# A change to a kernel

A Trainium2 kernel in raw Bass. Each change is traced through the code before it is run; then its result is given, and at the end why.

## The inputs

From the reference program:

~~~python
kernel_name = 'mk_decoder_postln_d1_seqx_r4_5d1401'
~~~

The reference program's inputs, by name, type and shape:

~~~text
x: float32 [32, 112, 256]
ctx_1024: float32 [32, 375, 256]
L0_attn_Wq: float32 [256, 256]
L0_attn_bq: float32 [256]
L0_attn_Wk: float32 [256, 256]
L0_attn_bk: float32 [256]
L0_attn_Wv: float32 [256, 256]
L0_attn_bv: float32 [256]
L0_attn_Wo: float32 [256, 256]
L0_attn_bo: float32 [256]
L0_xattn_in_proj_weight: float32 [768, 256]
L0_xattn_in_proj_bias: float32 [768]
L0_xattn_out_proj_weight: float32 [256, 256]
L0_xattn_out_proj_bias: float32 [256]
L0_xattn_lambda_q1: float32 [8]
L0_xattn_lambda_k1: float32 [8]
L0_xattn_lambda_q2: float32 [8]
L0_xattn_lambda_k2: float32 [8]
L0_ffn_gate_w: float32 [8, 256]
L0_ffn_w1: float32 [8, 1024, 256]
L0_ffn_w2: float32 [8, 256, 1024]
L0_ffn_w3: float32 [8, 1024, 256]
~~~

## The kernel

This version passes the check below. Parts that the changes do not touch are left out, as marked.

~~~python
from contextlib import ExitStack
import concourse.bass as bass
from concourse import mybir
F32 = mybir.dt.float32
F16 = mybir.dt.float16
I32 = mybir.dt.int32
ACT = mybir.ActivationFunctionType
ALU = mybir.AluOpType
AX = mybir.AxisListType
B, T, D = 32, 112, 256
S, SC = 375, 125
H, DH = 16, 16
KD = D // 128
NT = B * T
EXP, FF = 8, 1024
# ... lines 16 to 18 left out
VROW = H * VW
TERMS = 3
STACK = TERMS * 32
PAIRS = H // 2
WSCALE = 64.0
WCOLS = 2 * KD * FF + FF // 128 * D
CUTS = B // EXP
CUT = WCOLS // CUTS
class Phase:
    def __init__(self, nc, ctx, name):
        self.nc, self.ctx, self.name, self.semaphores = nc, ctx, name, []
        ctx.callback(self.close)
# ... lines 31 to 33 left out
    def sb(self, name, shape, dt):
        return self.ctx.enter_context(self.nc.sbuf_tensor(f"{self.name}_{name}", shape, dt))
    def ps(self, name, shape, dt=F32):
        return self.ctx.enter_context(self.nc.psum_tensor(f"{self.name}_{name}", shape, dt))
    def sem(self, name):
        self.semaphores.append(self.nc.alloc_semaphore(f"{self.name}_{name}"))
        return self.semaphores[-1]
    def sems(self, name, n):
        return [self.sem(f"{name}{i}") for i in range(n)]
# ... lines 43 to 54 left out
    def count(self, per, lag=0, off=None):
# ... lines 56 to 60 left out
def wait_alone(eng, sem, value, holds):
    eng.wait_ge(*holds)
    wait(eng, sem, value)
def wait(eng, sem, value):
    if not isinstance(value, int) or value > 0:
        eng.wait_ge(sem, value)
def pipeline(eng, body, count, unroll, first, lead, lag):
    for c in range(-lead, count + lag):
# ... lines 69 to 74 stand in the diff
V_TILES = 4
PX_GROUPS_AT = ((0, 1), (2, 3), (4, 5), (6, 7))
PC_GROUPS_AT = ((0,), (1,), (2, 3), (4, 5))
def groups_before(n):
    u, r = divmod(n, 4)
    return 26 * u + (8 + 6 * (r - 1) if r else 0)
def turned_before(n):
    u, r = divmod(n, 4)
    return 10 * u + (4 + 2 * (r - 1) if r else 0)
def halves_stored(n):
    if n < 0:
        return 0
    u, r = divmod(n, 4)
    return (96 * u + (64 if r == 0 else 96)) if r % 2 == 0 else (64 * u + (32 if r == 1 else 64))
def values_stored(n):
    u, r = divmod(n, 4)
    return 16 * (u + (1 if r == 2 else 0)) if r % 2 == 0 else 16 * (2 * u + (1 if r == 1 else 2))
# ... lines 92 to 104 stand in the diff
    parts = 4
    step_at = {"turn": (1, -4), "row0": (1, 1), "heads": (2, -2), "query": (2, -4), "out0": (3, -1), "proj": (3, -2)}
    names = list(step_at)
    on = lambda b: 0 <= b < B
    is_px = lambda n: n % 4 == 0
    with ExitStack() as ctx:
        ph = Phase(nc, ctx, "front")
        w = ph.sb("w", [128, 6, KD, D], F32)
        w_hi = ph.sb("w_hi", [128, 6, KD, D], F16)
        w_lo = ph.sb("w_lo", [128, 6, KD, D], F16)
# ... lines 115 to 119 left out
        src = ph.sb("src", [128, 2, KD, PC_W], F32)
        src_hi = ph.sb("src_hi", [128, 2, KD, PC_W], F16)
        src_lo = ph.sb("src_lo", [128, 2, KD, PC_W], F16)
        t_hi = ph.sb("t_hi", [128, 2, 4, PC_W], F16)
        t_lo = ph.sb("t_lo", [128, 2, 4, PC_W], F16)
        v = ph.sb("v", [SC, 2, V_TILES, VROW], F32)
        val = ph.sb("val", [T, 2, CHUNK, VROW + 16], F32)
        kst = ph.sb("kst", [STACK + 1, 2, PAIRS, PX_W], F16)
        qst = ph.sb("qst", [STACK + 1, 2, 2, PAIRS, PX_W], F16)
        mx = ph.sb("mx", [T, nb, H], F32)
        neg_mx = ph.sb("neg_mx", [H, nb, T], F16)
# ... lines 131 to 143 left out
        y_hi = ph.sb("y_hi", [128, nb, KD, T], F16)
        y_lo = ph.sb("y_lo", [128, nb, KD, T], F16)
        q_hi = ph.sb("q_hi", [128, nb, KD, T], F16)
        q_lo = ph.sb("q_lo", [128, nb, KD, T], F16)
        bank_max = ph.ps("bank_max", [128, 512])
        bank_score = [ph.ps(f"bank_score{i}", [128, 512]) for i in range(2)]
# ... lines 150 to 153 left out
        w_hi_ready, w_ready, consts_loaded, ident_ready, zeros_ready, ones_ready = (ph.sem(s) for s in (
            "w_hi_ready", "w_ready", "consts_loaded", "ident_ready", "zeros_ready", "ones_ready"))
        early_zeros, early_ones, early_loaded = (ph.sem(s) for s in ("early_zeros", "early_ones", "early_loaded"))
        src_loaded, halves_out, values_out = ph.sems("src_loaded", 2), ph.sems("halves_out", 2), ph.sems("values_out", 2)
        src_hi_ready, src_ready, group_full, t_hi_ready, group_read = (ph.sem(s) for s in (
            "src_hi_ready", "src_ready", "group_full", "t_hi_ready", "group_read"))
        stack_loaded = ph.sems("stack_loaded", 2)
        row_loaded, x_loaded, x_stored, side_stored = (ph.sems(s, nb) for s in (
            "row_loaded", "x_loaded", "x_stored", "side_stored"))
        max_full, max_read, scores_full, probs_ready, probs_used, out_read = (ph.sem(s) for s in (
            "max_full", "max_read", "scores_full", "probs_ready", "probs_used", "out_read"))
        full = {n: ph.sem(f"full_{n}") for n in names}
        read = {n: ph.sem(f"read_{n}") for n in names}
        recip_ready, stats_ready, mv_ready, x_bias_ready, small_ready, y_ready, y_hi_ready, q_hi_ready = (
            ph.sem(s) for s in ("recip_ready", "stats_ready", "mv_ready", "x_bias_ready", "small_ready", "y_ready",
# ... lines 169 to 174 left out
        v_out = cross_v.rearrange("(c j p) n -> p c j n", j=V_TILES, p=SC)
# ... lines 176 to 181 left out
        with nc.Block() as block:
            @block.sync
            def _(sp):
                def load_src(n):
# ... lines 186 to 188 left out
                    where = px_src[:, :, bass.ts(n // 4, PX_W)] if is_px(n) else pc_src[:, :, bass.ts(pc_item(n), PC_W)]
                    sp.dma_start(src[:, n % 2, :, 0:width(n)], where).then_inc(src_loaded[n % 2], 16)
# ... lines 191 to 208 left out
                def store_turned(n, i):
                    s = n % 2
                    wait(sp, group_read, groups_before(n) + KD * (i + 1))
                    for half, tile in enumerate((t_hi, t_lo)):
                        if is_px(n):
                            where = (stack_q, stack_k)[i][n // 4, half].rearrange("(m p) n -> p m n", p=128)
                        else:
                            where = cross_k[half].rearrange("(m p) n -> p m n", p=128)[:, :, bass.ts(pc_item(n), PC_W)]
# ... lines 217 to 221 left out
                def load_stacks(n):
# ... lines 223 to 227 left out
                    wait(sp, scores_full, parts * (4 * u - 4))
                    for term, half in enumerate((0, 1, 0)):
                        sp.dma_start(kst[32 * term:32 * term + 32, s],
                                     stack_q[u, half].rearrange("(q g) n -> q g n", g=PAIRS)).then_inc(stack_loaded[s], 16)
                    for term, half in enumerate((0, 0, 1)):
                        for i in range(2):
                            row = 32 * term + 16 * i
                            sp.dma_start(qst[row:row + 16, s, i],
                                         stack_k[u, half].rearrange("(q g) n -> q g n", g=PAIRS)[16 * i:16 * i + 16]
                                         ).then_inc(stack_loaded[s], 16)
                for c in range(-4, B + 4):
# ... lines 239 to 241 left out
                    if on(c + 3):
                        b = c + 3
                        wait(sp, x_bias_ready, b - nb + 1)
                        sp.dma_start(x_in[:, b % nb], a["x"][bass.ts(b, T), :]).then_inc(x_loaded[b % nb], 16)
                    load_stacks(n - 1)
                    if on(c + 1):
                        b = c + 1
                        at = slice((b % CHUNK) * T, (b % CHUNK + 1) * T)
                        wait(sp, read["row0"], b + 1)
                        sp.dma_start(qst[STACK:STACK + 1, (b // CHUNK) % 2, :, :, at].rearrange("o u g t -> o (u g) t"),
                                     neg_mx[:, b % nb]).then_inc(row_loaded[b % nb], 16)
                    if 0 <= n < ITEMS:
                        store_turned(n, 0)
                    if on(c - 3):
                        b = c - 3
                        wait(sp, y_ready, b + 1)
                        sp.dma_start(x1[bass.ts(b, T), 0:D], y[:, b % nb]).then_inc(x_stored[b % nb], 16)
                    if on(c - 4):
                        b = c - 4
                        wait(sp, read["query"], b + 1)
                        for half, tile in enumerate((q_hi, q_lo)):
                            sp.dma_start(cross_q[half].rearrange("(m p) n -> p m n", p=128)[:, :, bass.ts(b, T)],
                                         tile[:, b % nb]).then_inc(side_stored[b % nb], 16)
                    if 0 <= n < ITEMS and is_px(n):
                        store_turned(n, 1)
                    if c == B:
                        for p in range(2):
# ... lines 269 to 274 stand in the diff
                    sp.wait_ge(halves_out[p], halves_stored(ITEMS - 2 + p))
                    sp.wait_ge(values_out[p], values_stored(ITEMS - 2 + p))
                for p in range(nb):
# ... lines 278 to 284 stand in the diff
                    if not 0 <= n < ITEMS:
                        return
                    s, cols = n % 2, slice(0, width(n))
                    wait(pool, src_loaded[s], 16 * (n // 2 + 1))
                    wait(pool, group_full, groups_before(n - 1) if n else 0)
                    pool.tensor_copy(src_hi[:, s, :, cols], src[:, s, :, cols]).then_inc(src_hi_ready, 1)
                    wait(pool, src_hi_ready, n + 1)
                    pool.tensor_tensor(src_lo[:, s, :, cols], src[:, s, :, cols], src_hi[:, s, :, cols],
# ... lines 293 to 297 left out
                pool.memset(kst[STACK:STACK + 1], 1.0).then_inc(ones_ready, 1)
                pool.wait_ge(ones_ready, 3)
                for i, constant in enumerate((-0.5, EPS, -1.0)):
                    pool.memset(power[:, i:i + 1], constant).then_inc(ident_ready, 1)
                pool.memset(ident[:], 0.0).then_inc(ident_ready, 1)
                pool.wait_ge(ident_ready, 4)
# ... lines 304 to 310 stand in the diff
                    if on(c):
                        p = c % nb
                        wait(pool, x_loaded[p], 16 * (c // nb + 1))
                        wait(pool, read["proj"], c - nb + 1)
                        pool.tensor_tensor(x_bias[:, p], x_in[:, p], b_out[:], ALU.add).then_inc(x_bias_ready, 1)
                    if on(c - 3):
# ... lines 317 to 328 left out
            def _(act):
# ... lines 330 to 341 left out
                for c in range(-4, B + 4):
                    n = c + 4
                    for e in range(parts):
                        if e == 1 and on(c - 1):
                            b = c - 1
                            wait(act, probs_used, parts * (b + 1))
                            wait(act, full["out0"], b - 1)
                            nc.scalar.activation(outs[:, b % 2], bank_out[:, 0:4 * T], ACT.Copy).then_inc(out_read, 1)
                        if on(c):
                            k = parts * c + e
                            wait(act, scores_full, k + 1)
                            wait(act, probs_used, k - 3)
                            nc.scalar.activation(probs[:, k % 4], bank_score[e % 2][0:T, 0:4 * T], ACT.Exp,
                                                 scale=SELF_SCALE).then_inc(probs_ready, 1)
# ... lines 356 to 369 left out
                        if e == 1 and on(c + 1):
                            b = c + 1
                            wait(act, full["row0"], b + 1)
                            wait(act, row_loaded[b % nb], 16 * (b // nb))
                            nc.scalar.activation(neg_mx[:, b % nb], bank_of("row0")[0:H, 0:T], ACT.Copy, scale=-1.0).then_inc(read["row0"], 1)
# ... lines 375 to 391 left out
            def _(dve):
                nc.vector.memset(qst[:], 0.0).then_inc(zeros_ready, 1)
                nc.vector.memset(cqst[:], 0.0).then_inc(early_zeros, 1)
# ... lines 395 to 399 left out
                def evacuate(n, j):
# ... lines 401 to 413 left out
                    if is_px(n):
                        u = n // 4
                        wait(dve, probs_used, parts * (4 * u - 4))
                        rows, out, i = T, val[:, u % 2, tile, 0:VROW], 0
                    else:
                        wait(dve, values_out[s], values_stored(n) - 16)
                        rows, out, i = SC, v[:, s, tile], 1
                    nc.vector.tensor_tensor(out.rearrange("p (h w) -> p h w", w=VW)[:, :, 0:DH],
                                            bank[0:rows, 0:D].rearrange("p (h w) -> p h w", w=DH),
                                            bias_v[0:rows, i].rearrange("p (h w) -> p h w", w=DH), ALU.add).then_inc(group_read, 1)
                for c in range(-4, B + 4):
                    n = c + 4
                    for e in range(parts):
                        if e == 1 and on(c - 3):
                            wait(dve, stats_ready, c - 2)
                        if on(c + lead):
                            b = c + lead
                            wait(dve, max_full, parts * b + e + 1)
                            nc.vector.tensor_reduce(mx[:, b % nb].rearrange("p (u g) -> p u g", u=2)[:, :, 2 * e:2 * e + 2],
                                                    bank_max[0:T, 0:4 * T].rearrange("p (u g t) -> p u g t", u=2, t=T),
                                                    AX.X, ALU.max).then_inc(max_read, 1)
# ... lines 435 to 472 left out
            def _(pe):
                pe.wait_ge(ident_ready, 5)
                def project(n, j):
# ... lines 476 to 488 left out
                    for at, (kd, wt, xt) in enumerate(terms):
# ... lines 490 to 493 left out
                        else:
                            rows = T if is_px(n) else SC
                            at_row = (j - turned) * rows
                            last = nc.tensor.matmul(bank[0:rows, 0:D], xt[:, s, kd, at_row:at_row + rows], wt[:, i, kd, :], **flags)
                    last.then_inc(group_full, 1)
                def scores(b, e):
                    s, cols = (b // CHUNK) % 2, slice((b % CHUNK) * T, (b % CHUNK + 1) * T)
                    if e == 0:
                        wait(pe, row_loaded[b % nb], 16 * (b // nb + 1))
                    wait(pe, probs_ready, parts * b + e - 1)
                    for at in range(2):
                        g = 2 * e + at
                        last = nc.tensor.matmul(bank_score[e % 2][0:T, at * 2 * T:(at + 1) * 2 * T], kst[:, s, g, cols],
                                                qst[:, s, :, g, cols], start=True, stop=True)
                    last.then_inc(scores_full, 1)
                def maxima(b, e):
                    s, cols = (b // CHUNK) % 2, slice((b % CHUNK) * T, (b % CHUNK + 1) * T)
                    if e == 0:
                        wait(pe, stack_loaded[s], 144 * (b // CHUNK // 2 + 1))
                    wait(pe, max_read, parts * b + e)
                    for u in range(2):
                        for at in range(2):
                            g = 2 * e + at
                            last = nc.tensor.matmul(bank_max[0:T, (2 * u + at) * T:(2 * u + at + 1) * T],
                                                    qst[0:STACK, s, u, g, cols], kst[0:STACK, s, g, cols], start=True, stop=True)
                    last.then_inc(max_full, 1)
                def weigh(b, e):
                    u, tile = divmod(b, CHUNK)
# ... lines 522 to 525 left out
                    wait(pe, probs_ready, k + 1)
# ... lines 527 to 530 left out
                    last.then_inc(probs_used, 1)
                def step(c, name):
# ... lines 533 to 540 left out
                    if name == "row0":
                        wait(pe, max_read, parts * (b + 1))
                        last = nc.tensor.transpose(bank[0:H, 0:T], mx[:, p], ident[0:T, 0:T])
                    elif name == "out0":
# ... lines 545 to 547 left out
                    elif name == "heads":
# ... lines 549 to 551 left out
                    elif name == "proj":
# ... lines 553 to 555 left out
                    elif name == "turn":
# ... lines 557 to 559 left out
                    elif name == "query":
# ... lines 561 to 567 left out
                for c in range(-4, B + 4):
# ... lines 569 to 572 left out
                    for e in range(parts):
                        todo = groups_at(n, e)
                        if on(c):
                            scores(c, e)
                        if on(c + lead):
                            maxima(c + lead, e)
# ... lines 579 to 588 left out
ROW = D + 4
CAP = NT + 256
BLOCK = 256
BT = BLOCK // 128
BLOCKS = (2 * NT + EXP * (BLOCK - 1)) // BLOCK
FC = FF // 128
DUMMY = EXP * CAP
# ... lines 596 to 598 left out
UNITS = 2 * H
GROUPS, CHUNKS = UNITS // 4, S // SC
PARTS = GROUPS * CHUNKS
CROSS_SCALE = 1.0 / (DH // 2) ** 0.5
STEP_AT = {"score": (0, -2), "row1": (3, 0), "out1": (7, -1), "heads": (11, -1), "proj": (13, -1),
           "row0": (15, 1), "out0": (18, 0), "turn": (22, -1)}
READ_AT = {"score": (1, -2), "row1": (4, 0), "out1": (8, -1), "heads": (12, -1), "proj": (14, -1),
# ... lines 606 to 618 left out
    for n, (lo, hi) in enumerate(ROUTE_GROUPS):
        start = lo + 2 * (c - hi - 2)
        if c >= hi + 2 and start < hi:
            return n, range(start, min(start + 2, hi))
    return None, ()
def cross(nc, a, cross_k, cross_q, cross_v, x1, w_halves, routed, rows, table_i, table_f, w, kst, qst):
    nb = CROSS_RING
# ... lines 626 to 632 stand in the diff
        w_out = ph.sb("w_out", [128, KD, D], F32)
        b_out = ph.sb("b_out", [T, D], F32)
        val = ph.sb("val", [SC, nb, CHUNKS * VROW + 16], F32)
        mx = ph.sb("mx", [T, nb, UNITS], F32)
        neg_mx = ph.sb("neg_mx", [16, nb, 2, T], F16)
        probs = ph.sb("probs", [SC, PROBS, 4 * T], F32)
        outs = ph.sb("outs", [128, 2, 4 * T], F32)
# ... lines 640 to 654 left out
        ew_half = ph.sb("ew_half", [128, 2, CUT], F16)
        y_t = ph.sb("y_t", [128, nb, KD, T], F32)
        score = ph.sb("score", [T, B, EXP], F32)
# ... lines 658 to 662 left out
        both = ph.sb("both", [T, B, EXP], F16)
        slot_i = ph.sb("slot_i", [T, 2, B], I32)
# ... lines 665 to 668 left out
        earlier = ph.sb("earlier", [T, T], F16)
        ones = ph.sb("ones", [T, 128], F16)
# ... lines 671 to 679 left out
        tb = {n: ph.sb(n, [128, BLOCKS], F32) for n in ("first", "used", "off", "off2", "row", "wexp")}
# ... lines 681 to 685 left out
        coef = ph.sb("coef", [T, 8, 2], F32)
        bank_max = [ph.ps(f"bank_max{i}", [128, 2, 512]) for i in range(2)]
        bank_score = [ph.ps(f"bank_score{i}", [128, 512]) for i in range(2)]
        bank_out = ph.ps("bank_out", [128, 512])
        bank = ph.ps("bank_step", [128, 512])
        consts_loaded, consts_ready, ident_ready, stacks_ready, lam_ready, lam_prod_ready = (ph.sem(s) for s in (
# ... lines 692 to 699 stand in the diff
        recip_ready, weight_ready, heads_ready, stats_ready, mv_ready, x_bias_ready, small_ready, y_ready = (
            ph.sem(s) for s in ("recip_ready", "weight_ready", "heads_ready", "stats_ready", "mv_ready",
                                "x_bias_ready", "small_ready", "y_ready"))
        ew_loaded, ew_stored, ew_big_ready, ew_hi_ready, ew_ready = (ph.sem(s) for s in (
            "ew_loaded", "ew_stored", "ew_big_ready", "ew_hi_ready", "ew_ready"))
        route_consts, route_ops, gap_ready, ex_ready, both_ready, rank_full, rank_read, slots_ready, scattered = (
            ph.sem(s) for s in ("route_consts", "route_ops", "gap_ready", "ex_ready", "both_ready", "rank_full", "rank_read",
                                "slots_ready", "scattered"))
        table_ops, pad_ready, padding_ready, padded, w_first = (ph.sem(s) for s in (
            "table_ops", "pad_ready", "padding_ready", "padded", "w_first"))
# ... lines 710 to 716 stand in the diff
            @block.sync
            def _(sp):
                sp.dma_start(w_out[:], a["xo_t"].rearrange("(k p) n -> p k n", p=128)).then_inc(consts_loaded, 16)
                sp.dma_start(b_out[:], a["xbo"][None, :].to_broadcast([T, D])).then_inc(consts_loaded, 16)
                sp.dma_start(gate_w[:], a["gate_t"].rearrange("(k p) n -> p k n", p=128)).then_inc(consts_loaded, 16)
                for i in range(4):
                    sp.dma_start(lam_in[:, i], a[f"lambda{i}"][None, :].to_broadcast([T, DH // 2])).then_inc(consts_loaded, 16)
                sp.wait_ge(stacks_ready, 1)
                def load(b):
                    p = b % nb
                    wait(sp, scores_full, PARTS * (b - nb + 1))
                    wait(sp, probs_used, PARTS * (b - nb + 1))
                    if b >= 2:
                        load_cross(sp, b, cross_k, cross_q, kst, qst, loaded[p])
                    sp.dma_start(val[:, p, 0:CHUNKS * VROW].rearrange("p (c n) -> p c n", c=CHUNKS),
                                 cross_v.rearrange("(b c p) n -> p b c n", c=CHUNKS, p=SC)[:, b]).then_inc(val_loaded[p], 16)
                    wait(sp, x_bias_ready, b - nb + 1)
                    sp.dma_start(x_in[:, p], x1[bass.ts(b, T), :]).then_inc(x_loaded[p], 16)
# ... lines 735 to 742 stand in the diff
                    if on(c + lead + 1):
                        load(c + lead + 1)
                    if on(c + 1):
                        row(c + 1, 0)
                    if c == B:
                        wait(sp, ew_stored, 16 * CUTS)
# ... lines 749 to 752 left out
                for e in range(EXP):
                    at = sp.value_load(pad_row[0:1, e:e + 1], min_val=0, max_val=DUMMY - BLOCK)
                    sp.dma_start(routed[bass.ds(at, BLOCK), :].rearrange("(p j) n -> p j n", j=BT), pad[:]).then_inc(padded, 16)
# ... lines 756 to 759 left out
            def _(pool):
                pool.dma_start(ew[:], a["experts"][0]).then_inc(ew_loaded, 16)
                pool.memset(val[:, :, CHUNKS * VROW:], 0.0).then_inc(stacks_ready, 1)
# ... lines 763 to 775 left out
                pool.iota(rows[:, :, D:D + 1], pattern=[[T, B], [0, 1]], base=0, channel_multiplier=1, **small_numbers).then_inc(route_consts, 1)
# ... lines 777 to 789 left out
                def scatter(n, b):
                    wait(pool, slots_ready, n + 1)
                    for k in range(2):
                        pool.indirect_dma_start(routed[:, :], bass.IndirectOffsetOnAxis(ap=slot_i[:, k, b:b + 1], axis=0),
                                                rows[:, b, :], None).then_inc(scattered, 16)
                def split_weights(b):
                    wait(pool, ew_loaded, 16 * (b + 1))
                    wait(pool, ew_stored, 16 * b)
                    for i in range(pieces):
                        cols = slice(i * piece, (i + 1) * piece)
# ... lines 800 to 832 left out
                pool.wait_ge(ew_stored, 16 * B)
                pool.wait_ge(scattered, 32 * B)
            @block.scalar
            def _(act):
# ... lines 837 to 839 left out
                def half_out(b, h):
                    wait(act, probs_used, PARTS * b + (h + 1) * PARTS // 2)
                    wait(act, full[f"out{h}"], b)
                    nc.scalar.activation(outs[:, h], bank_out[:, 0:4 * T], ACT.Copy).then_inc(out_read[h], 1)
                def step_read(b, name):
                    p = b % nb
# ... lines 846 to 852 stand in the diff
                        nc.scalar.activation(heads_t[:, p], bank[:, 0:KD * T].rearrange("p (k t) -> p k t", k=KD),
                                             ACT.Copy).then_inc(read[name], 1)
                    elif name == "turn":
                        wait(act, full["score"], b - nb + 1)
                        nc.scalar.activation(y_t[:, p], bank[:, 0:KD * T].rearrange("p (k t) -> p k t", k=KD),
                                             ACT.Copy).then_inc(read[name], 1)
                    elif name == "score":
                        nc.scalar.activation(score[:, b], bank[0:T, 0:EXP], ACT.Copy).then_inc(read[name], 1)
                for c in range(first, last):
                    for e in range(PARTS):
                        if on(c):
                            n = PARTS * c + e
                            wait(act, scores_full, n + 1)
                            wait(act, probs_used, n + 1 - PROBS)
                            nc.scalar.activation(probs[:, e % PROBS], bank_score[e % 2][0:SC, 0:4 * T], ACT.Exp,
                                                 scale=CROSS_SCALE).then_inc(probs_ready, 1)
# ... lines 869 to 871 left out
                        if e == NORMALISE_AT and on(c - 1):
# ... lines 873 to 875 left out
                            nc.scalar.activation(rows[:, b, 0:D], r[:, p], ACT.Identity, scale=small[:, p, 1:2],
                                                 bias=small[:, p, 3:4]).then_inc(y_ready, 1)
                        for name in ("row1", "heads", "row0", "turn", "score"):
# ... lines 879 to 888 left out
            def _(dve):
# ... lines 890 to 905 left out
                def normalise(b, h):
                    p = b % nb
                    name = f"out{h}"
                    us = slice(16 * h, 16 * h + 16)
# ... lines 910 to 926 left out
                def route(n, at):
# ... lines 928 to 930 left out
                    s = score[:, lo:hi]
# ... lines 932 to 935 left out
                    if at == 2:
                        wait(dve, read["score"], hi)
# ... lines 938 to 940 left out
                    elif at == 3:
# ... lines 942 to 944 left out
                    elif at == 4:
                        after(3)
                        tt(pick[:, 0:size], equal[:, 0:size], of_expert(prio[:]), ALU.mult).then_inc(route_ops, 1)
                    elif at == 5:
                        after(4)
                        reduce(top[:, 0:size], pick[:, 0:size], AX.X, ALU.max).then_inc(route_ops, 1)
                    elif at == 6:
                        after(5)
                        tt(onehot[:, 0, 0:size], pick[:, 0:size], of_batch(top[:, 0:size]), ALU.is_equal).then_inc(route_ops, 1)
                    elif at == 7:
# ... lines 955 to 957 left out
                    elif at == 8:
                        after(7)
                        reduce(best[:, 1, 0:size], second[:, 0:size], AX.X, ALU.max).then_inc(route_ops, 1)
                    elif at == 9:
# ... lines 962 to 964 left out
                    elif at == 10:
                        after(9)
                        tt(pick[:, 0:size], equal[:, 0:size], of_expert(prio[:]), ALU.mult).then_inc(route_ops, 1)
                    elif at == 11:
                        after(10)
                        reduce(top[:, 0:size], pick[:, 0:size], AX.X, ALU.max).then_inc(route_ops, 1)
                    elif at == 12:
                        after(11)
                        tt(onehot[:, 1, 0:size], pick[:, 0:size], of_batch(top[:, 0:size]), ALU.is_equal).then_inc(route_ops, 1)
                    elif at == 13:
                        after(12)
                        tt(both[:, lo:hi], onehot[:, 0, 0:size], onehot[:, 1, 0:size], ALU.add).then_inc(both_ready, 1)
                    elif at == 14:
                        nc.vector.scalar_tensor_tensor(out=absv[:, 0:size], in0=s, scalar=-1.0, in1=s,
                                                       op0=ALU.mult, op1=ALU.max).then_inc(route_ops, 1)
                    elif at == 15:
# ... lines 981 to 983 left out
                    elif at == 16:
# ... lines 985 to 988 left out
                    elif at == 17:
# ... lines 990 to 992 left out
                    elif at == 18:
                        after(17)
                        reduce(den[:, :, 0:size], picked[:, :, 0:size], AX.X, ALU.add).then_inc(route_ops, 1)
                    elif at == 19:
                        after(18)
                        for i in range(2):
                            nc.vector.reciprocal(rows[:, lo:hi, D + 2 + i], den[:, i, 0:size]).then_inc(route_ops, 1)
                    elif at == 20:
                        tt(named[:, 0:size], onehot[:, 0, 0:size], of_expert(expert[:]), ALU.mult).then_inc(route_ops, 1)
                    elif at == 21:
                        after(21)
                        reduce(rows[:, lo:hi, D + 1], named[:, 0:size], AX.X, ALU.add).then_inc(route_ops, 1)
                    elif at == PARTS + 5:
# ... lines 1006 to 1009 left out
                    elif at == PARTS + 6:
# ... lines 1011 to 1014 left out
                    elif at == PARTS + 7:
                        after(25)
                        reduce(slot[:, :, 0:size], pos[:, :, 0:size], AX.X, ALU.add).then_inc(route_ops, 1)
                    elif at == PARTS + 8:
                        after(26)
                        nc.vector.tensor_copy(slot_i[:, :, lo:hi], slot[:, :, 0:size]).then_inc(slots_ready, 1)
                for c in range(first, last):
                    for e in range(PARTS):
                        g, k = divmod(e, CHUNKS)
                        if e == AGGREGATE_AT and on(c - 1):
                            wait(dve, stats_ready, c)
                        if k != 1 and on(c + lead):
# ... lines 1027 to 1033 stand in the diff
                            nc.vector.bn_aggr(mv[:, p], stats[:, p]).then_inc(mv_ready, 1)
                        for h in range(2):
                            at, lag = READ_AT[f"out{h}"]
                            if at == e and on(c + lag):
                                normalise(c + lag, h)
                        if e == READ_AT["proj"][0] and on(c - 1):
                            b = c - 1
# ... lines 1041 to 1051 left out
                        if n is not None:
                            route(n, PARTS + e)
# ... lines 1054 to 1075 left out
                then(tt(tb["off2"][:], tb["off"][:], tb["used"][:], ALU.mult))
                then(v.scalar_tensor_tensor(out=tb["row"][:], in0=table_f[:, 0], scalar=float(CAP), in1=tb["off2"][:],
                                            op0=ALU.mult, op1=ALU.add))
                then(v.tensor_scalar(tb["wexp"][:], table_f[:, 0], float(EXP - 1), float(CUTS), ALU.min, ALU.mult))
                v.tensor_scalar(table_f[:, 1], block_no[:], float(BLOCK), None, ALU.mult)
                then(v.tensor_copy(table_i[:, 0], tb["row"][:]))
                then(v.tensor_copy(table_i[:, 1], tb["wexp"][:]))
# ... lines 1083 to 1108 stand in the diff
                    if g == 0:
                        wait(pe, val_loaded[p], 16 * (b // nb + 1))
                    if at == 0:
                        wait(pe, out_read[1 - h], b + h)
                    for k in range(CHUNKS):
                        e = g * CHUNKS + k
                        wait(pe, probs_ready, PARTS * b + e + 1)
                        for i in range(4):
                            col = k * VROW + (2 * g + i // 2) * VW
                            last = nc.tensor.matmul(bank_out[32 * i:32 * i + 32, at * T:(at + 1) * T],
                                                    val[:, p, col:col + 32], probs[:, e % PROBS, i * T:(i + 1) * T],
                                                    start=k == 0, stop=k == CHUNKS - 1)
                        last.then_inc(probs_used, 1)
                def step(c, name):
# ... lines 1123 to 1131 left out
                    if name in ("row0", "row1"):
                        h = int(name[-1])
                        wait(pe, max_read, 2 * GROUPS * b + GROUPS * (h + 1))
                        last = nc.tensor.transpose(bank[0:16, 0:T], mx[:, p, 16 * h:16 * h + 16], ident[0:T, 0:T])
                    elif name in ("out0", "out1"):
# ... lines 1137 to 1143 left out
                    elif name == "heads":
# ... lines 1145 to 1147 left out
                    elif name == "proj":
# ... lines 1149 to 1153 left out
                    elif name == "turn":
                        wait(pe, y_ready, b + 1)
                        for k in range(KD):
                            last = nc.tensor.transpose(bank[:, k * T:(k + 1) * T], rows[:, b, 128 * k:128 * k + 128], ident[0:T, 0:T])
                    elif name == "score":
# ... lines 1159 to 1162 left out
                def rank(n):
# ... lines 1164 to 1167 left out
                    wait(pe, read["row1"], min(hi + 3, B))
                    wait(pe, read["score"], min(hi + 1, B))
                    wait(pe, both_ready, n + 1)
                    flat = both[:, lo:hi].rearrange("p b e -> p (b e)")
                    nc.tensor.matmul(bank[0:T, 0:size * EXP], earlier[:], flat, start=True, stop=size == 1)
                    for back in range(1, size):
                        nc.tensor.matmul(bank[0:T, back * EXP:size * EXP], ones[:, 0:T], both[:, lo:hi - back].rearrange("p b e -> p (b e)"),
                                         start=False, stop=back == size - 1)
                    for i in range(size):
                        last = nc.tensor.matmul(bank[:, 256:256 + EXP], ones[:], both[:, lo + i], start=i == 0, stop=i == size - 1)
                    last.then_inc(rank_full, 1)
# ... lines 1179 to 1188 stand in the diff
                                weigh(b, before)
                        for name, (at, lag) in STEP_AT.items():
                            if at == e and on(c + lag):
                                step(c, name)
                        n = ended_group(c - 2)
                        if e == RANK_AT and n is not None:
                            rank(n)
def experts(nc, routed, weights, w, table_i, table_f, y_out):
    with ExitStack() as ctx:
        ph = Phase(nc, ctx, "experts")
        rows = ph.sb("rows", [128, 2, BT, ROW], F32)
        x_hi = ph.sb("x_hi", [128, 2, KD, BLOCK], F16)
        x_lo = ph.sb("x_lo", [128, 2, KD, BLOCK], F16)
        gated = ph.sb("gated", [128, 2, BLOCK], F32)
        hid = ph.sb("hid", [128, 2, BLOCK], F32)
        h_hi = ph.sb("h_hi", [128, 2, FC, BLOCK], F16)
        h_lo = ph.sb("h_lo", [128, 2, FC, BLOCK], F16)
# ... lines 1206 to 1218 left out
        ident_ready = ph.sem("ident_ready")
        w_loaded, rows_loaded, y_stored = ph.sems("w_loaded", 2), ph.sems("rows_loaded", 2), ph.sems("y_stored", 2)
        x_turned, x_hi_ready, x_ready, h_full, gated_ready, hid_ready, h_hi_ready, h_ready, y_full, y_ready = (
            ph.sem(n) for n in ("x_turned", "x_hi_ready", "x_ready", "h_full", "gated_ready", "hid_ready",
                                "h_hi_ready", "h_ready", "y_full", "y_ready"))
        meta, meta2, meta_done = (ph.sem(n) for n in ("meta", "meta2", "meta_done"))
        def cols(p, half, col, n):
            return w[:, p, col // CUT, half, col % CUT:col % CUT + n]
        w13 = lambda p, half, mat, k, f: cols(p, half, (mat * KD + k) * FF + f * 128, 128)
        w2 = lambda p, half, f: cols(p, half, 2 * KD * FF + f * D, D)
        with nc.Block() as block:
            @block.sync
            def _(sp):
                def body(s):
# ... lines 1233 to 1235 left out
                    row = sp.value_load(table_i[0:1, 0, bass.ds(j, 1)], min_val=0, max_val=DUMMY)
                    expert = sp.value_load(table_i[0:1, 1, bass.ds(j, 1)], min_val=0, max_val=CUTS * (EXP - 1))
                    wait(sp, x_turned, s.count(1, -1))
                    wait_alone(sp, meta_done, s.count(1, -1), (ident_ready, 2))
                    sp.dma_start(rows[:, p], routed[bass.ds(row, BLOCK), :].rearrange("(i p) n -> p i n", p=128)).then_inc(rows_loaded[p], 16)
# ... lines 1241 to 1243 left out
                    sp.dma_start(w[:, p].rearrange("p q h n -> p q (h n)"), weights[bass.ds(expert, CUTS)].rearrange("q p h n -> p q (h n)")).then_inc(w_loaded[p], 16)
                pipeline(sp, body, BLOCKS, 2, 3, 1, 0)
            @block.gpsimd
            def _(pool):
# ... lines 1248 to 1251 left out
                def body(s):
# ... lines 1253 to 1256 left out
                    for i in range(BT):
                        wait(pool, y_ready, s.count(BT, 0, i + 1))
                        pool.indirect_dma_start(y_out[:, :], bass.IndirectOffsetOnAxis(ap=dest_i[:, p, i:i + 1], axis=0),
# ... lines 1260 to 1264 left out
            def _(act):
# ... lines 1266 to 1275 left out
                def body(s):
# ... lines 1277 to 1293 left out
                    elif s.live(1):
# ... lines 1295 to 1297 left out
            def _(dve):
# ... lines 1299 to 1308 left out
                def destinations(s):
                    p, j = s.slot(), s.item()
                    col = lambda c: rows[:, p, :, D + c]
                    wait(dve, rows_loaded[p], s.uses() * 16)
                    wait(dve, y_stored[p], (s.uses() - 1) * (16 * BT))
                    nc.vector.tensor_tensor(first[:, p], col(1), table_f[:, 0, bass.ds(j, 1)].to_broadcast([128, BT]), ALU.is_equal).then_inc(meta, 1)
# ... lines 1315 to 1321 left out
                    nc.vector.scalar_tensor_tensor(out=spare[:, p], in0=col(1), scalar=0.0,
                                                   in1=table_f[:, 1, bass.ds(j, 1)].to_broadcast([128, BT]),
# ... lines 1324 to 1329 left out
                def body(s):
# ... lines 1331 to 1343 left out
                    elif s.live(1):
# ... lines 1345 to 1347 left out
            def _(pe):
                pe.wait_ge(ident_ready, 2)
                def turn(s):
# ... lines 1351 to 1353 left out
                    for k in range(KD):
                        for i in range(BT):
                            last = nc.tensor.transpose(bank_x[:, k * BLOCK + i * 128:k * BLOCK + i * 128 + 128],
                                                       rows[:, p, i, k * 128:(k + 1) * 128], ident[:])
                    last.then_inc(x_turned, 1)
                def body(s):
# ... lines 1360 to 1376 left out
                    for f in range(FC):
                        wait(pe, h_ready, s.count(FC, 0, f + 1))
                        for i in range(BT):
                            if f == 0:
                                wait(pe, y_ready, s.count(BT, -1, i + 1))
                            for n, (ht, wh) in enumerate(((h_hi, 0), (h_hi, 1), (h_lo, 0))):
                                end = f == FC - 1 and n == TERMS - 1
# ... lines 1384 to 1388 left out
def finish(nc, rows, y_in, out):
    chunks = 4
    n = B // chunks
    with ExitStack() as ctx:
        ph = Phase(nc, ctx, "finish")
# ... lines 1394 to 1402 left out
        stored, consts_ready, half_sum, sum_ready, stats_ready, mv_ready, small, out_ready = (
            ph.sem(s) for s in ("stored", "consts_ready", "half_sum", "sum_ready", "stats_ready", "mv_ready",
                                "small", "out_ready"))
        batches = lambda a: a.rearrange("(c i t) n -> c t i n", c=chunks, i=n)
        x = rows[:, :, 0:D].rearrange("t (c i) n -> t c i n", c=chunks)
# ... lines 1408 to 1456 left out
def decoder(nc, a):
    dram = lambda name, shape, dt: nc.dram_tensor(name, shape, dt)
    with ExitStack() as ctx:
        stack_q = dram("stack_q", [B // CHUNK, 2, D, PX_W], F16)
        stack_k = dram("stack_k", [B // CHUNK, 2, D, PX_W], F16)
        cross_q = dram("cross_q", [2, D, NT], F16)
        cross_k = dram("cross_k", [2, D, B * S], F16)
        cross_v = dram("cross_v", [B * S, VROW], F32)
        x1 = dram("x1", [NT, D], F32)
# ... lines 1466 to 1473 stand in the diff
        rows = ctx.enter_context(nc.sbuf_tensor("rows", [T, B, ROW], F32))
        w = ctx.enter_context(nc.sbuf_tensor("w", [128, 2, CUTS, 2, CUT], F16))
        cross(nc, a, cross_k, cross_q, cross_v, x1, w_halves, routed, rows, table_i, table_f, w, ckst, cqst)
        experts(nc, routed, w_halves, w, table_i, table_f, y)
        finish(nc, rows, y, a["out"])
def kernel(x, ctx_1024, L0_attn_Wq, L0_attn_bq, L0_attn_Wk, L0_attn_bk, L0_attn_Wv, L0_attn_bv, L0_attn_Wo, L0_attn_bo,
# ... lines 1480 to 1487 left out
    def units(a):
        lead = a.shape[:-1]
        return np.moveaxis(a.reshape(*lead, PAIRS, 2, DH), -3, -1).reshape(*lead, D)
# ... lines 1491 to 1495 left out
    arrays = {
        "x": x,
        "x_t": x.T,
        "ctx_t": np.asarray(ctx_1024).reshape(B * S, D).T,
# ... lines 1500 to 1519 left out
    return got.reshape(B, T, D)
~~~

## The check

Each version is built for the chip and then run in the instruction-level simulator with its race detector on. The run must end, and the outputs must be finite and agree with the reference within bounds. A version can fail by a data race, a semaphore race, a deadlock, NaN or inf, wrong values, a read of memory that it has not written, or a refusal by the build. The simulator fills memory that was never written with NaN and refuses most reads of bytes that still belong to an earlier tile. The race detector takes semaphore waits and drains, with what follows from them, as order. Queue order serves between TensorE's matmuls and transposes, except in the row-tile case below; on another engine it does not order a compute instruction's write after an earlier compute instruction's read, whatever the distance. It also counts as data races, when nothing orders them, two engines on one PSUM bank and 32-partition quadrant, reads included; two matmuls from different row tiles of one tiling mode into one bank and quadrant; and two Pool instructions in which different Q7 cores both read or both write the same 16 partitions, the cores being counted from each operand's start partition. A wait on an engine's compute instruction covers its earlier compute instructions. Most reads of SBUF or PSUM bytes last written under another tensor's name are refused, padding included.

## Change 1, to the kernel above

~~~diff
--- before.py
+++ after.py
@@ -69,6 +69,7 @@
         body(Step(None, c, unroll, count))
 SELF_SCALE = 1.0 / D ** 0.5
 CROSS_RING = 3
+TILE_ROWS = 16 * TERMS
 CHUNK = 4
 PX_W, PC_W = CHUNK * T, 500
 ITEMS = B
@@ -92,13 +93,15 @@
 def load_cross(sp, b, cross_k, cross_q, kst, qst, sem):
     p = b % CROSS_RING
     for term, half in enumerate((0, 1, 0)):
-        sp.dma_start(kst[32 * term:32 * term + 32, p],
-                     cross_k[half].rearrange("(g r) n -> r g n", r=32)[:, :, bass.ts(b, S)]).then_inc(sem, 16)
+        src = cross_k[half].rearrange("(g j r) n -> j r g n", j=2, r=16)
+        for j in range(2):
+            row = 64 * j + 16 * term
+            sp.dma_start(kst[row:row + 16, p], src[j, :, :, bass.ts(b, S)]).then_inc(sem, 16)
     for term, half in enumerate((0, 0, 1)):
         src = cross_q[half].rearrange("(g i r) n -> i r g n", i=4, r=8)
         for i in range(4):
-            row = 32 * term + 8 * i
-            sp.dma_start(qst[row:row + 8, p, :, i * T:(i + 1) * T], src[i, :, :, bass.ts(b, T)]).then_inc(sem, 16)
+            row = 64 * (i // 2) + 16 * term + 8 * (i % 2)
+            sp.dma_start(qst[row:row + 8, p, :, (i % 2) * T:(i % 2 + 1) * T], src[i, :, :, bass.ts(b, T)]).then_inc(sem, 16)
 def front(nc, a, stack_q, stack_k, cross_q, cross_k, cross_v, x1, ckst, cqst):
     nb = 4
     lead = 2
@@ -269,6 +272,7 @@
                             wait(sp, halves_out[p], halves_stored(ITEMS - 2 + p))
                             wait(sp, side_stored[p], 32)
                         wait(sp, early_zeros, 1)
+                        wait(sp, early_ones, 1)
                         for b in range(2):
                             load_cross(sp, b, cross_k, cross_q, ckst, cqst, early_loaded)
                 for p in range(2):
@@ -278,7 +282,7 @@
                     uses = (B - 1 - p) // nb + 1
                     sp.wait_ge(x_stored[p], 16 * uses)
                     sp.wait_ge(side_stored[p], 32 * uses)
-                sp.wait_ge(early_loaded, 16 * 30)
+                sp.wait_ge(early_loaded, 2 * 16 * 6 * TERMS)
             @block.gpsimd
             def _(pool):
                 def split_src(n):
@@ -304,7 +308,7 @@
                 pool.affine_select(out=ident[:], in_=ident[:], compare_op=ALU.not_equal, fill=1.0, base=0,
                                    pattern=[[-1, 128]], channel_multiplier=1).then_inc(ident_ready, 1)
                 pool.wait_ge(ident_ready, 5)
-                pool.memset(ckst[STACK:STACK + 1], 1.0).then_inc(early_ones, 1)
+                pool.memset(ckst[:], 1.0).then_inc(early_ones, 1)
                 pool.wait_ge(early_ones, 1)
                 pool.wait_ge(consts_loaded, 16 * 8)
                 for c in range(-4, B + 4):
@@ -626,7 +630,7 @@
     lead = 1
     names = list(STEP_AT)
     on = lambda b: 0 <= b < B
-    pair_w = 4 * T
+    units_of = lambda m: m.rearrange("p (h j g i) -> p h g i j", h=2, j=2, i=2)
     with ExitStack() as ctx:
         ph = Phase(nc, ctx, "cross")
         ident = ph.sb("ident", [128, 128], F32)
@@ -692,8 +696,8 @@
             "consts_loaded", "consts_ready", "ident_ready", "stacks_ready", "lam_ready", "lam_prod_ready"))
         loaded, val_loaded, x_loaded = (ph.sems(s, nb) for s in ("loaded", "val_loaded", "x_loaded"))
         row_loaded = [ph.sems(f"row_loaded{h}_", nb) for h in range(2)]
-        max_full, max_read, scores_full, probs_ready, probs_used = (ph.sem(s) for s in (
-            "max_full", "max_read", "scores_full", "probs_ready", "probs_used"))
+        max_full, max_read, half_full, scores_full, probs_ready, probs_used = (ph.sem(s) for s in (
+            "max_full", "max_read", "half_full", "scores_full", "probs_ready", "probs_used"))
         out_read = ph.sems("out_read", 2)
         full = {n: ph.sem(f"full_{n}") for n in names}
         read = {n: ph.sem(f"read_{n}") for n in names}
@@ -710,7 +714,7 @@
         pieces = 3
         piece = CUT // pieces
         consts = 7
-        loads = 16 * TERMS * 5
+        loads = 16 * TERMS * 6
         stacks_loaded = lambda b: loads * (b // nb + (0 if b % nb < 2 else 1))
         first, last = -lead - 1, B + 3
         with nc.Block() as block:
@@ -735,8 +739,10 @@
                 def row(b, h):
                     p = b % nb
                     wait(sp, read[f"row{h}"], b + 1)
-                    sp.dma_start(qst[STACK:STACK + 1, p, 4 * h:4 * h + 4, :].rearrange("o g (i t) -> o (g i) t", t=T),
-                                 neg_mx[:, p, h]).then_inc(row_loaded[h][p], 16)
+                    for j in range(2):
+                        at = 64 * j + TILE_ROWS
+                        sp.dma_start(qst[at:at + 1, p, 4 * h:4 * h + 4, :].rearrange("o g (i t) -> o (g i) t", t=T),
+                                     neg_mx[8 * j:8 * j + 8, p, h]).then_inc(row_loaded[h][p], 16)
                 for c in range(first, last):
                     if on(c):
                         row(c, 1)
@@ -846,7 +852,7 @@
                     wait(act, full[name], b + 1)
                     if name in ("row0", "row1"):
                         h = int(name[-1])
-                        wait(act, row_loaded[h][p], 16 * (b // nb))
+                        wait(act, row_loaded[h][p], 32 * (b // nb))
                         nc.scalar.activation(neg_mx[:, p, h], bank[0:16, 0:T], ACT.Copy, scale=-1.0).then_inc(read[name], 1)
                     elif name == "heads":
                         wait(act, full["proj"], b - nb + 1)
@@ -1027,7 +1033,7 @@
                             b = c + lead
                             n = 2 * g + k // 2
                             wait(dve, max_full, 2 * GROUPS * b + n + 1)
-                            nc.vector.tensor_reduce(mx[:, b % nb, 2 * n:2 * n + 2], bank_max[n % 2][0:T, :, 0:S],
+                            nc.vector.tensor_reduce(units_of(mx[:, b % nb])[:, g // 4, g % 4, k // 2], bank_max[n % 2][0:T, :, 0:S],
                                                     AX.X, ALU.max).then_inc(max_read, 1)
                         if e == AGGREGATE_AT and on(c - 1):
                             p = (c - 1) % nb
@@ -1083,26 +1089,49 @@
             @block.tensor
             def _(pe):
                 pe.wait_ge(ident_ready, 5)
-                def scores(b, e):
-                    g, k = divmod(e, CHUNKS)
+                def before_scores(b, e):
                     p = b % nb
                     if e == 0:
                         wait(pe, loaded[p], stacks_loaded(b))
                     if e % (PARTS // 2) == 0:
-                        wait(pe, row_loaded[e // (PARTS // 2)][p], 16 * (b // nb + 1))
+                        wait(pe, row_loaded[e // (PARTS // 2)][p], 32 * (b // nb + 1))
                     wait(pe, probs_ready, PARTS * b + e - 1)
-                    nc.tensor.matmul(bank_score[e % 2][0:SC, 0:pair_w], kst[:, p, g, k * SC:(k + 1) * SC], qst[:, p, g, :],
-                                     start=True, stop=True).then_inc(scores_full, 1)
-                def maxima(b, n):
+                def score(b, e, j):
+                    g, k = divmod(e, CHUNKS)
                     p = b % nb
-                    if n == 0:
+                    rows = slice(64 * j, 64 * j + TILE_ROWS + 1)
+                    return nc.tensor.matmul(bank_score[e % 2][0:SC, 2 * j * T:2 * (j + 1) * T], kst[rows, p, g, k * SC:(k + 1) * SC],
+                                            qst[rows, p, g, :], start=True, stop=True)
+                def maximum(b, n, j):
+                    g, i = divmod(n, 2)
+                    p = b % nb
+                    if n == 0 and j == 1:
                         wait(pe, loaded[p], stacks_loaded(b))
-                    wait(pe, max_read, 2 * GROUPS * b + n - 1)
-                    for i in range(2):
-                        u = 2 * n + i
-                        last = nc.tensor.matmul(bank_max[n % 2][0:T, i, 0:S], qst[0:STACK, p, u // 4, (u % 4) * T:(u % 4 + 1) * T],
-                                                kst[0:STACK, p, u // 4, :], start=True, stop=True)
-                    last.then_inc(max_full, 1)
+                    if j == 1:
+                        wait(pe, max_read, 2 * GROUPS * b + n - 1)
+                    rows = slice(64 * j, 64 * j + TILE_ROWS)
+                    return nc.tensor.matmul(bank_max[n % 2][0:T, j, 0:S], qst[rows, p, g, i * T:(i + 1) * T],
+                                            kst[rows, p, g, :], start=True, stop=True)
+                def scores_and_maxima(c, e):
+                    b, (g, k) = c + lead, divmod(e, CHUNKS)
+                    first_tile = 1 if k == 2 else 0
+                    if on(c):
+                        before_scores(c, e)
+                        half = score(c, e, first_tile)
+                        if not on(b):
+                            half.then_inc(half_full, 1)
+                    if on(b):
+                        if k == 0:
+                            maximum(b, 2 * g, 1)
+                            maximum(b, 2 * g, 0).then_inc(max_full, 1)
+                        elif k == 1:
+                            maximum(b, 2 * g + 1, 1)
+                        else:
+                            maximum(b, 2 * g + 1, 0).then_inc(max_full, 1)
+                    if on(c):
+                        if not on(b):
+                            wait(pe, half_full, PARTS * (c - B + lead) + e + 1)
+                        score(c, e, 1 - first_tile).then_inc(scores_full, 1)
                 def weigh(b, g):
                     p = b % nb
                     h, at = divmod(g, GROUPS // 2)
@@ -1179,10 +1208,7 @@
                 for c in range(first, last):
                     for e in range(PARTS):
                         g, k = divmod(e, CHUNKS)
-                        if on(c):
-                            scores(c, e)
-                        if k != 1 and on(c + lead):
-                            maxima(c + lead, 2 * g + k // 2)
+                        scores_and_maxima(c, e)
                         if k == 1:
                             b, before = (c, g - 1) if g else (c - 1, GROUPS - 1)
                             if on(b):
@@ -1466,8 +1492,8 @@
         w_halves = dram("w_halves", [B, 128, 2, CUT], F16)
         routed = dram("routed", [DUMMY + BLOCK, ROW], F32)
         y = dram("y", [3 * NT + BLOCKS * BLOCK, D], F32)
-        ckst = ctx.enter_context(nc.sbuf_tensor("ckst", [STACK + 1, CROSS_RING, PAIRS, S], F16))
-        cqst = ctx.enter_context(nc.sbuf_tensor("cqst", [STACK + 1, CROSS_RING, PAIRS, 4 * T], F16))
+        ckst = ctx.enter_context(nc.sbuf_tensor("ckst", [64 + TILE_ROWS + 1, CROSS_RING, PAIRS, S], F16))
+        cqst = ctx.enter_context(nc.sbuf_tensor("cqst", [64 + TILE_ROWS + 1, CROSS_RING, PAIRS, 2 * T], F16))
         table_i = ctx.enter_context(nc.sbuf_tensor("table_i", [128, 2, BLOCKS], I32))
         table_f = ctx.enter_context(nc.sbuf_tensor("table_f", [128, 2, BLOCKS], F32))
         front(nc, a, stack_q, stack_k, cross_q, cross_k, cross_v, x1, ckst, cqst)
~~~

### Trace

1. The hunks, in order.
 - `TILE_ROWS = 48`.
 - `load_cross`: `kst`/`qst` rows move to 64j+16·term, and `qst` columns shrink to 2T.
 - front: a wait on `early_ones`, a new `early_loaded` total, and a memset of all of `ckst`.
 - cross: `units_of` replaces `pair_w`; semaphore `half_full`; `loads` = 288.
 - `row`: two DMAs; `row_loaded` waits count 32.
 - DVE reduce: `mx` columns are permuted.
 - PE: `scores`/`maxima` become row-tiled matmuls in `scores_and_maxima`, on `bank_score` and `bank_max`.
 - `ckst`/`cqst` get 113 partitions, and `cqst` gets 2T columns.

2. Load layout. `"(g j r) n -> j r g n"` with j=2, r=16 gives g=8=PAIRS, and each source is [16, 8, 375], as is `kst[row:row + 16, p]`. Rows are 0, 16, 32 for j=0 and 64, 80, 96 for j=1. For `qst`, unit i=3 of term 2 goes to row 64+32+8=104, columns T to 2T. K rows of (g, j) hold the 16 dimensions of units 2j and 2j+1, so the query's row offset 8(i%2) matches. The other 8 rows of each column block must be zero; `nc.vector.memset(cqst[:], 0.0)` writes them, under that name. The layout agrees.

3. Do the load counts agree? One call makes 3·2 + 3·4 = 18 DMAs, 288 increments. `loads = 16 * TERMS * 6` is 288. Front waits for `2 * 16 * 6 * TERMS` = 576, two calls. `stacks_loaded(0)`=0 (preloaded), `stacks_loaded(2)`=288 and `stacks_loaded(3)`=288. Slot 0's first in-phase load is b=3, so the counts fit.

4. The ones rows. `pool.memset(ckst[:], 1.0)` now covers rows that the loads later write. Could a load land first? `wait(sp, early_ones, 1)` precedes the loop of `load_cross`, so the memset is complete. Rows 48 and 112 keep 1.0, since loads end at rows 47 and 111. Rows 49 to 63 are not in any matmul slice. Later reads remain under the name `ckst`. This closes.

5. The maximum's path. For n, g=n//2 and i=n%2; tile j yields unit 2j+i of group g in `bank_max[n % 2][0:T, j, 0:S]`. DVE writes `units_of(...)[:, g // 4, g % 4, k // 2]`, columns 16h+8j+2(g%4)+i for j=0,1. For n=0 these are columns 0 and 8; for n=15, g=7, h=1, i=1, they are 23 and 31. The transpose over `16*h:16*h+16` puts them in partitions 8j+2g'+i. `row` sends `neg_mx[8*j:8*j+8]` into row 64j+48 in (g i) order, 8·T elements each side. Thus each score column i of tile j gets its own unit's maximum.

6. `row` posts two increments of 16, so after batch b in slot p the value is 32(b//3+1). PE waits for that, and ACT waits for 32(b//nb) before rewriting `neg_mx`. At b=31 PE waits for 352, and slot 1 has had 11 uses. No partial count serves as a completion.

7. Counts on PE. For b=0 (c=-1) only maxima run: k=0 issues n=2g on tiles 1 and 0, k=1 issues n=2g+1 tile 1, and k=2 issues tile 0 with `max_full`. One increment per n, 16 per batch, matches DVE's `2 * GROUPS * b + n + 1`. DVE skips k=1, so it consumes n=2g at k=0 and n=2g+1 at k=2. At g=3, k=1 PE needs `max_read` ≥ 16b+6, the read of n=5 from g=2; no cycle appears. Each `bank_max` is [128, 2, 512] fp32, two banks, and j selects the bank; row tiles 0 and 1 never share one there.

8. `scores_full` sits on the second score matmul of each e, 24 per batch. A wait on it covers the first too, by the stated coverage of earlier instructions. ACT thus reads both halves finished, and the next use of the bank, at e+2, waits `probs_ready` ≥ 24b+e+1 in value terms, which is the exp of e. Loads into the slot wait for `scores_full` of batch b-3, and that batch's maxima are earlier on PE. These reads close.

9. Are the two score matmuls legal and ordered with each other? Operands start at partitions 0 and 64, with K=49: row tiles of one 64-row mode. Both write `bank_score[e % 2][0:SC, ...]`, columns 0 to 223 and 224 to 447, in one 2 KiB bank and the same four quadrants. A second `start=True` clears bits only, not data, and nothing accumulates. So the values survive, but the bank sharing needs an order: the Trainium skill's PSUM page says different row tiles may not access one bank at the same time and leaves it to software to synchronise them.

10. Run it at the tail: c=31, b=32, not on(b). The first score increments `half_full`, and PE waits `24*(31-32+1)+e+1` = e+1 before the second. 24 increments, waits 1 to 24; ordered.

11. Run the middle: c=5, b=6, e=0. `half = score(c, 0, 0)` gets no increment. Then `maximum(6, 0, 1)`, `maximum(6, 0, 0)`, `score(c, 0, 1)`. The only wait between is `max_read` ≥ 16·6-1 = 95. It covers PE instructions up to the maximum whose `max_full` DVE had taken, all before `score(c, 0, 0)`. At e=1: score tile 0, maximum tile 1, score tile 1; the wait is `max_read` ≥ 96, again older. At e=2: score tile 1, maximum tile 0 with no wait, score tile 0.

12. Does the interposed maximum supply the order? It shares its row tile with the second score, so maximum to second score is ordered by the queue. The first score to the maximum crosses row tiles, and no wait that covers the first score, and no drain, stands before the second. At e=0 the later tile 0 maximum follows the first score but is itself on another tile than the last score. So no accepted chain joins the two scores. The tensor engine page says matmuls start and complete in program order, and a 375-column maximum outlasts a 224-column score; on that footing the second score would physically start after the first ended. That is a timing argument, deliberate in `first_tile`, but it is not a semaphore wait or drain.

13. Space shrinks for `cqst` (half the columns) and `ckst` keeps its bytes per partition, so no limit is approached. The memset, reduce output with stride 8 in SBUF, and DMAs are ordinary operands.

14. Weighing: layouts, counts, ones rows and waits all close. What remains is certain on every schedule from c=0 to 30: two row tiles writing one bank and quadrant with no accepted order. The forecast is a bank conflict reported as a data race; the doubt is whether the detector credits in-order completion through the intervening maximum, in which case the version would pass.

Verdict before the run: it fails with a data race (chance of passing: 42 in 100).

### Result

The version failed with a data race.

~~~text
PsumBankConflict: PSUM bank conflict (core 0): PE WRITE(cross_bank_score0) and the earlier PE WRITE(cross_bank_score0) both use PSUM bank 4, partitions 0-31, and nothing orders them: the earlier instruction is PE instruction #3298 and engine PE is only synchronized with PE instructions through #3295. PSUM collision: two Tensor Engine matmuls from different row tiles (stationary operands at SBUF partitions 0 and 64, tiling mode 64x128) write the same PSUM bank quadrant (partitions 0-124 and 0-124) without ordering. The PE array runs different row tiles of one tiling mode concurrently; on trn2 this is NRT error 1004 (PSUM_COLLISION) at 4 or more fp32 columns per matmul and silently wrong sums at 1-2 columns.
Prior Instruction I-15890 :  PE Matmult wait:S[cross_row_loaded0_0]>=32 out=[dt.float32@cross_bank_score0_set:[[512, 125], [1, 224]]] in=[dt.float16@cqst_set:[[5376, 49], [1, 224]], dt.float16@ckst_set:[[9000, 49], [1, 125]]] start_tensor_calc=True stop_tensor_calc=True tile_size=(64, 128) tile_position=(0, 0) 
Current Instruction I-15894 :  PE Matmult out=[dt.float32@cross_bank_score0_set+224:[[512, 125], [1, 224]]] in=[dt.float16@cqst_set+344064:[[5376, 49], [1, 224]], dt.float16@ckst_set+576000:[[9000, 49], [1, 125]]] start_tensor_calc=True stop_tensor_calc=True tile_size=(64, 128) tile_position=(64, 0)  update:S[cross_scores_full]++1
~~~

## Trying a fix

Step 12 already found this: the message's prior write is `score(c, e, first_tile)` at tile (0, 0), the current one the tile (64, 0) score, both in bank 4. PE #3298 lies past the synchronized #3295. The repair here supplies a completion wait whenever `on(c)`, not only at the tail.

~~~diff
--- before.py
+++ after.py
@@ -1118,7 +1118,5 @@
                     if on(c):
                         before_scores(c, e)
-                        half = score(c, e, first_tile)
-                        if not on(b):
-                            half.then_inc(half_full, 1)
+                        score(c, e, first_tile).then_inc(half_full, 1)
                     if on(b):
                         if k == 0:
@@ -1130,6 +1128,5 @@
                             maximum(b, 2 * g + 1, 0).then_inc(max_full, 1)
                     if on(c):
-                        if not on(b):
-                            wait(pe, half_full, PARTS * (c - B + lead) + e + 1)
+                        wait(pe, half_full, PARTS * c + e + 1)
                         score(c, e, 1 - first_tile).then_inc(scores_full, 1)
                 def weigh(b, g):
~~~

Every first score now increments `half_full`, and its partner waits for exactly that count, 1 through 768, so the two row tiles are ordered. The wait follows its own increment in the queue and adds no cycle; the next increment follows the wait. `bank_max` separates its tiles by bank. The remaining risk is a second fault beyond the first message, in code that the run had not reached, since the counts and layouts recount cleanly. Chance of passing: 90 in 100.

The patched version passed the check.

The run confirms that the completion wait orders the two row tiles in every batch; the patched version was not run on a chip. It cures the fault as the stated rule defines it. It gives up PE's freedom to issue the second score before the first completes, but the maxima still lie ahead of that wait. The other row-tile pair, in `maximum`, needs no mending, since `j` selects its bank.

## Why change 1 failed

The rule that decides the case is in the check and on the Trainium skill's PSUM page: matmuls from different row tiles of one tiling mode may not write one bank and quadrant at the same time, and queue order is not accepted between them. Before the change, one 97-row matmul computed all the score columns, so there was no row-tile pair.

Chip harm is unclear: the skill gives PSUM_COLLISION for overlapping writes, but the longer interposed 375-column maximum on the second score's tile (k=0, k=1, k=2 alike) likely keeps the 224-column scores apart; not run on a chip.

The trace in hindsight. Steps 9, 11 and 12 decided it. Step 11 has one false claim, "The only wait between is `max_read`": at n=0, j=1 `maximum` also runs `wait(pe, loaded[p], stacks_loaded(b))`, which for b=6 asks for 288·2 = 576. Those loads wait for `scores_full` and `probs_used` of 96, batches 0 to 3, which is PE work older than `score(5, 0, 0)`, so the finding stands. The first result settles step 14's doubt: the detector does not credit order through the intervening maximum. The conflict first appears at the first batch, within the range that step 14 gave. Step 12's point that the scores would not physically overlap is an inference and remains not run. The patched version's pass bears out the counts and layouts that the trace closed.

To carry over. When one matmul is split into matmuls on different row tiles that write the same PSUM bank and quadrant, check that a semaphore wait or a drain, or an order that follows from one, puts the first's completion before the second in every branch, the steady state as well as the tail.
